# Longer score look-ahead and a denser schedule of early score units in the projection phase

A Trainium2 kernel in raw Bass, reviewed for correctness before it was run.

## The reference

~~~python
import numpy as np
import jax
import jax.numpy as jnp
def _softmax(x, axis=-1):
    return jax.nn.softmax(x, axis=axis)
def _gelu(x):
    return jax.nn.gelu(x, approximate=True)
def _silu(x):
    return jax.nn.silu(x)
def _sigmoid(x):
    return jax.nn.sigmoid(x)
def _layernorm(x, axis=-1, eps=1e-05):
    m = jnp.mean(x, axis=axis, keepdims=True)
    v = jnp.var(x, axis=axis, keepdims=True)
    return (x - m) / jnp.sqrt(v + eps)
def _scatter_add(tgt, idx, src, axis=0):
    return tgt.at[idx].add(src)
def _segment_sum(src, seg, n):
    return jax.ops.segment_sum(src, seg, n)
kernel_name = 'mk_seq_postln_d1_jaxref_r4_d491ce'
def setup_inputs(seed: int=0):
    np.random.seed(seed)
    _w = jnp.asarray
    def _L0_attn_setup():
        import jax, jax.numpy as jnp
        import numpy as np
        from math import sqrt
        D, H, B, L = (256, 16, 2, 512)
        DK = D // H
        def linear(x, w, b):
            return x @ w.T + b
        def conv1d(x, w, b, padding, groups=1):
            y = jax.lax.conv_general_dilated(x, w, window_strides=(1,), padding=(padding,), dimension_numbers=('NCH', 'OIH', 'NCH'), feature_group_count=groups)
            return y + b[None, :, None]
        key = jax.random.key(seed)
        ks = jax.random.split(key, 26)
        def n(k, shape, s=0.02):
            return jax.random.normal(k, shape, jnp.float32) * s
        return {'x': jax.random.normal(ks[0], (B, L, D), jnp.float32), 'Wq_w': n(ks[1], (D, D)), 'Wq_b': n(ks[2], (D,)), 'Wk_w': n(ks[3], (D, D)), 'Wk_b': n(ks[4], (D,)), 'Wv_w': n(ks[5], (D, D)), 'Wv_b': n(ks[6], (D,)), 'convq_w': n(ks[7], (D, D, 3)), 'convq_b': n(ks[8], (D,)), 'convk_w': n(ks[9], (D, D, 3)), 'convk_b': n(ks[10], (D,)), 'qproj_w': n(ks[11], (D, 2 * D)), 'qproj_b': n(ks[12], (D,)), 'kproj_w': n(ks[13], (D, 2 * D)), 'kproj_b': n(ks[14], (D,)), 'tau1_w': n(ks[15], (2 * D, 1, 3)), 'tau1_b': n(ks[16], (2 * D,)), 'tau2_w': n(ks[17], (H, 2 * D, 1)), 'tau2_b': n(ks[18], (H,)), 'del1_w': n(ks[19], (2 * D, 1, 3)), 'del1_b': n(ks[20], (2 * D,)), 'del2_w': n(ks[21], (H, 2 * D, 1)), 'del2_b': n(ks[22], (H,)), 'out_w': n(ks[23], (D, D)), 'out_b': n(ks[24], (D,))}
    _L0_attn_in = _L0_attn_setup()
    def _L0_ffn_setup():
        import jax, jax.numpy as jnp
        import numpy as np
        BLOCK = 32
        BETA = 4.0
        RANGE_SCALE = 0.5
        FP4_MAX = 6.0
        TINY = 1e-30
        def _fp4_round(a):
            e = jnp.clip(jnp.floor(jnp.log2(jnp.maximum(a, TINY))), 0.0, 2.0)
            step = jnp.exp2(e - 1.0)
            return jnp.round(a / step) * step
        def mxfp4_pseudo_quant(x, delta, block_size=BLOCK, beta=BETA, range_scale=RANGE_SCALE):
            shp = x.shape
            xb = x.reshape(-1, block_size)
            amax = jnp.max(jnp.abs(xb), axis=-1, keepdims=True)
            e = jnp.floor(jnp.log2(jnp.maximum(amax, TINY)))
            scale = jnp.where(amax > 0, jnp.exp2(e - 2.0), 1.0)
            d = range_scale * jnp.tanh(beta * delta)
            scale = scale * jnp.exp2(d)
            xs = xb / scale
            q = jnp.sign(xs) * _fp4_round(jnp.clip(jnp.abs(xs), 0.0, FP4_MAX))
            y = scale * (xs + jax.lax.stop_gradient(q - xs))
            return y.reshape(shp)
        key = jax.random.key(seed)
        ks = jax.random.split(key, 5)
        B, S, D_IN, D_OUT = (4, 2048, 256, 256)
        x = jax.random.normal(ks[0], (B, S, D_IN), dtype=jnp.float32)
        weight = jax.random.normal(ks[1], (D_OUT, D_IN), dtype=jnp.float32) * 0.02
        bias = jax.random.normal(ks[2], (D_OUT,), dtype=jnp.float32) * 0.02
        delta_w = jax.random.normal(ks[3], (D_OUT, D_IN // BLOCK), dtype=jnp.float32) * 0.01
        delta_act = jax.random.normal(ks[4], (1,), dtype=jnp.float32) * 0.01
        return {'x': x, 'weight': weight, 'bias': bias, 'delta_w': delta_w, 'delta_act': delta_act}
    _L0_ffn_in = _L0_ffn_setup()
    _d = {'L0_attn_x': _L0_attn_in['x'], 'L0_attn_Wq_w': _L0_attn_in['Wq_w'], 'L0_attn_Wq_b': _L0_attn_in['Wq_b'], 'L0_attn_Wk_w': _L0_attn_in['Wk_w'], 'L0_attn_Wk_b': _L0_attn_in['Wk_b'], 'L0_attn_Wv_w': _L0_attn_in['Wv_w'], 'L0_attn_Wv_b': _L0_attn_in['Wv_b'], 'L0_attn_convq_w': _L0_attn_in['convq_w'], 'L0_attn_convq_b': _L0_attn_in['convq_b'], 'L0_attn_convk_w': _L0_attn_in['convk_w'], 'L0_attn_convk_b': _L0_attn_in['convk_b'], 'L0_attn_qproj_w': _L0_attn_in['qproj_w'], 'L0_attn_qproj_b': _L0_attn_in['qproj_b'], 'L0_attn_kproj_w': _L0_attn_in['kproj_w'], 'L0_attn_kproj_b': _L0_attn_in['kproj_b'], 'L0_attn_tau1_w': _L0_attn_in['tau1_w'], 'L0_attn_tau1_b': _L0_attn_in['tau1_b'], 'L0_attn_tau2_w': _L0_attn_in['tau2_w'], 'L0_attn_tau2_b': _L0_attn_in['tau2_b'], 'L0_attn_del1_w': _L0_attn_in['del1_w'], 'L0_attn_del1_b': _L0_attn_in['del1_b'], 'L0_attn_del2_w': _L0_attn_in['del2_w'], 'L0_attn_del2_b': _L0_attn_in['del2_b'], 'L0_attn_out_w': _L0_attn_in['out_w'], 'L0_attn_out_b': _L0_attn_in['out_b'], 'L0_ffn_weight': _L0_ffn_in['weight'], 'L0_ffn_bias': _L0_ffn_in['bias'], 'L0_ffn_delta_w': _L0_ffn_in['delta_w'], 'L0_ffn_delta_act': _L0_ffn_in['delta_act']}
    _x0 = _d['L0_attn_x']
    _d['L0_attn_x'] = jax.random.normal(jax.random.fold_in(jax.random.key(seed), 1), (2, 2048, 256), dtype=_x0.dtype)
    del _x0
    return _d
def reference(L0_attn_x, L0_attn_Wq_w, L0_attn_Wq_b, L0_attn_Wk_w, L0_attn_Wk_b, L0_attn_Wv_w, L0_attn_Wv_b, L0_attn_convq_w, L0_attn_convq_b, L0_attn_convk_w, L0_attn_convk_b, L0_attn_qproj_w, L0_attn_qproj_b, L0_attn_kproj_w, L0_attn_kproj_b, L0_attn_tau1_w, L0_attn_tau1_b, L0_attn_tau2_w, L0_attn_tau2_b, L0_attn_del1_w, L0_attn_del1_b, L0_attn_del2_w, L0_attn_del2_b, L0_attn_out_w, L0_attn_out_b, L0_ffn_weight, L0_ffn_bias, L0_ffn_delta_w, L0_ffn_delta_act):
    def _L0_attn_ref(x, Wq_w, Wq_b, Wk_w, Wk_b, Wv_w, Wv_b, convq_w, convq_b, convk_w, convk_b, qproj_w, qproj_b, kproj_w, kproj_b, tau1_w, tau1_b, tau2_w, tau2_b, del1_w, del1_b, del2_w, del2_b, out_w, out_b):
        import jax, jax.numpy as jnp
        import numpy as np
        from math import sqrt
        D, H, B, L = (256, 16, 2, 512)
        DK = D // H
        def linear(x, w, b):
            return x @ w.T + b
        def conv1d(x, w, b, padding, groups=1):
            y = jax.lax.conv_general_dilated(x, w, window_strides=(1,), padding=(padding,), dimension_numbers=('NCH', 'OIH', 'NCH'), feature_group_count=groups)
            return y + b[None, :, None]
        b_, l_, _ = x.shape
        q_in = linear(x, Wq_w, Wq_b).transpose(0, 2, 1)
        Q3 = conv1d(q_in, convq_w, convq_b, (1, 1))
        Q_cat = jnp.concatenate([q_in, Q3], axis=1).transpose(0, 2, 1)
        Q = linear(Q_cat, qproj_w, qproj_b).reshape(b_, l_, H, DK).transpose(0, 2, 1, 3)
        k_in = linear(x, Wk_w, Wk_b).transpose(0, 2, 1)
        K3 = conv1d(k_in, convk_w, convk_b, (1, 1))
        K_cat = jnp.concatenate([k_in, K3], axis=1).transpose(0, 2, 1)
        K = linear(K_cat, kproj_w, kproj_b).reshape(b_, l_, H, DK).transpose(0, 2, 1, 3)
        V = linear(x, Wv_w, Wv_b).reshape(b_, l_, H, DK).transpose(0, 2, 1, 3)
        x_conv = x.transpose(0, 2, 1)
        tau = jax.nn.sigmoid(conv1d(jax.nn.gelu(conv1d(x_conv, tau1_w, tau1_b, (1, 1), groups=D), approximate=False), tau2_w, tau2_b, (0, 0)))
        delta = jax.nn.sigmoid(conv1d(jax.nn.gelu(conv1d(x_conv, del1_w, del1_b, (1, 1), groups=D), approximate=False), del2_w, del2_b, (0, 0)))
        scores = jnp.einsum('bhqd,bhkd->bhqk', Q, K) / sqrt(DK)
        scores = scores * tau[..., None] + delta[:, :, None, :]
        attn = jax.nn.softmax(scores, axis=-1)
        out = jnp.einsum('bhqk,bhkd->bhqd', attn, V)
        out = out.transpose(0, 2, 1, 3).reshape(b_, l_, D)
        return linear(out, out_w, out_b)
    def _L0_ffn_ref(x, weight, bias, delta_w, delta_act):
        import jax, jax.numpy as jnp
        import numpy as np
        BLOCK = 32
        BETA = 4.0
        RANGE_SCALE = 0.5
        FP4_MAX = 6.0
        TINY = 1e-30
        def _fp4_round(a):
            e = jnp.clip(jnp.floor(jnp.log2(jnp.maximum(a, TINY))), 0.0, 2.0)
            step = jnp.exp2(e - 1.0)
            return jnp.round(a / step) * step
        def mxfp4_pseudo_quant(x, delta, block_size=BLOCK, beta=BETA, range_scale=RANGE_SCALE):
            shp = x.shape
            xb = x.reshape(-1, block_size)
            amax = jnp.max(jnp.abs(xb), axis=-1, keepdims=True)
            e = jnp.floor(jnp.log2(jnp.maximum(amax, TINY)))
            scale = jnp.where(amax > 0, jnp.exp2(e - 2.0), 1.0)
            d = range_scale * jnp.tanh(beta * delta)
            scale = scale * jnp.exp2(d)
            xs = xb / scale
            q = jnp.sign(xs) * _fp4_round(jnp.clip(jnp.abs(xs), 0.0, FP4_MAX))
            y = scale * (xs + jax.lax.stop_gradient(q - xs))
            return y.reshape(shp)
        x_q = mxfp4_pseudo_quant(x, delta_act)
        w_q = mxfp4_pseudo_quant(weight, delta_w.reshape(-1, 1))
        return jnp.einsum('bsd,od->bso', x_q, w_q) + bias
    x = L0_attn_x
    x = _layernorm(x + _L0_attn_ref(x, L0_attn_Wq_w, L0_attn_Wq_b, L0_attn_Wk_w, L0_attn_Wk_b, L0_attn_Wv_w, L0_attn_Wv_b, L0_attn_convq_w, L0_attn_convq_b, L0_attn_convk_w, L0_attn_convk_b, L0_attn_qproj_w, L0_attn_qproj_b, L0_attn_kproj_w, L0_attn_kproj_b, L0_attn_tau1_w, L0_attn_tau1_b, L0_attn_tau2_w, L0_attn_tau2_b, L0_attn_del1_w, L0_attn_del1_b, L0_attn_del2_w, L0_attn_del2_b, L0_attn_out_w, L0_attn_out_b), axis=-1)
    x = _layernorm(x + _L0_ffn_ref(x, L0_ffn_weight, L0_ffn_bias, L0_ffn_delta_w, L0_ffn_delta_act), axis=-1)
    return x
_drawn_inputs = setup_inputs
def setup_inputs(seed=0):
    import zlib
    import numpy as np
    out = dict(_drawn_inputs(seed))
    spreads = {}
    factors = {'L0_attn_Wq_w': 8.0,
     'L0_attn_Wq_b': 8.0,
     'L0_attn_Wk_w': 8.0,
     'L0_attn_Wk_b': 64.0,
     'L0_attn_Wv_w': 8.0,
     'L0_attn_Wv_b': 4.495,
     'L0_attn_convq_w': 8.0,
     'L0_attn_convq_b': 8.0,
     'L0_attn_convk_w': 8.0,
     'L0_attn_convk_b': 200.0,
     'L0_attn_qproj_w': 8.0,
     'L0_attn_qproj_b': 8.0,
     'L0_attn_kproj_w': 8.0,
     'L0_attn_kproj_b': 200.0,
     'L0_attn_tau1_w': 25.328,
     'L0_attn_tau1_b': 32.247,
     'L0_attn_tau2_w': 22.442,
     'L0_attn_tau2_b': 63.369,
     'L0_attn_del1_w': 47.131,
     'L0_attn_del1_b': 64.0,
     'L0_attn_del2_w': 46.813,
     'L0_attn_del2_b': 200.0,
     'L0_attn_out_w': 4.512,
     'L0_ffn_bias': 2.919,
     'L0_ffn_delta_w': 3.943,
     'L0_attn_out_b': 5.136}
    for name, (base, spread) in spreads.items():
        noise = np.random.default_rng([zlib.crc32(name.encode()), seed]).standard_normal(out[name].shape)
        drawn = base * np.exp(spread * noise) if base else spread * noise
        out[name] = jnp.asarray(drawn.astype(out[name].dtype))
    for name, factor in factors.items():
        out[name] = (out[name] * factor).astype(out[name].dtype)
    return out
~~~

## The kernel before

This version passed the check below.

Parts that the change does not touch are left out, as marked.

~~~python
from contextlib import ExitStack
import concourse.bass as bass
from concourse import mybir
F32 = mybir.dt.float32
I32 = mybir.dt.int32
F32R = mybir.dt.float32r
BF16 = mybir.dt.bfloat16
ALU = mybir.AluOpType
ACT = mybir.ActivationFunctionType
AX = mybir.AxisListType
P = 128
NB, L, D = 2, 2048, 256
H, DK = 16, 16
CT = D // P
TAPS = 3
LP = L + TAPS - 1
CH = 512
NQ = L // CH
NCHUNK = NB * NQ
TT = CH // P
HG = 4
NG = NB * H // HG
NIT = NG * NQ
KT = L // P
HALF = P // 2
HH = HG // 2
K_PARTS = (0, 0, 1)
Q_PARTS = (0, 1, 0)
TERMS = len(K_PARTS)
ROW_AUG = TERMS * DK
ROW_MAX = ROW_AUG + 2
K_S = ROW_MAX
K_ST = ROW_MAX + 2
VW = DK + 1
ZW = 64
BLOCK = 32
NBLK = D // BLOCK
EPS = 1e-5
TINY = 1e-30
LN2 = 0.6931471805599453
ROOT_START = float(0x5F3759DF)
NEWTON = 3
EXPONENT = 0x7F800000
THREE = ((0, 0), (0, 1), (1, 0))
GROUP_DMAS = 2 * (TERMS + HH * TERMS + 1)
def chain(eng, sem, base=0):
    count = [0]
    def link(instruction):
        count[0] += 1
        instruction.then_inc(sem, 1)
        eng.wait_ge(sem, base + count[0])
    link.count = count
    return link
def high(eng, part, x):
    return eng.tensor_copy(part, x)
def low(eng, part, x, high_part):
    return eng.tensor_tensor(part, x, high_part.bitcast(F32), ALU.subtract)
def quantise(nc, link, v, x, n, work, scratch, small, factor):
    p2, sc, rs = small
    blocks = lambda t: t.rearrange("p n (k e) -> p (n k) e", e=BLOCK)
    wide = lambda t: t.unsqueeze(2).broadcast_to([P, n * NBLK, BLOCK])
    link(nc.vector.tensor_reduce(p2, blocks(x), AX.X, ALU.max, apply_absolute_value=True))
    link(nc.vector.tensor_scalar(p2, p2, TINY, None, ALU.max))
    link(nc.vector.tensor_scalar(p2.bitcast(I32), p2.bitcast(I32), EXPONENT, None, ALU.bitwise_and))
    if factor.shape[-1] == 1:
        link(nc.vector.tensor_scalar(sc, p2, 0.25, factor, ALU.mult, ALU.mult))
    else:
        link(nc.vector.scalar_tensor_tensor(sc, p2, 0.25, factor, ALU.mult, ALU.mult))
    link(nc.vector.reciprocal(rs, sc))
    link(nc.vector.tensor_tensor(blocks(work), blocks(x), wide(rs), ALU.mult))
    link(nc.vector.tensor_scalar(work, work, 6.0, -6.0, ALU.min, ALU.max))
    link(nc.vector.tensor_scalar(scratch.bitcast(I32), work.bitcast(I32), EXPONENT, None, ALU.bitwise_and))
    link(nc.vector.tensor_scalar(scratch, scratch, 1.0, 0.75 * 2.0**23, ALU.max, ALU.mult))
    link(nc.vector.tensor_tensor(work, work, scratch, ALU.add))
    link(nc.vector.tensor_tensor(work, work, scratch, ALU.subtract))
    return nc.vector.tensor_tensor(blocks(v), blocks(work), wide(sc), ALU.mult)
def layer_kernel(nc, t, out):
    dram = lambda name, shape, dt: nc.dram_tensor(name, shape, dt, kind="Internal").ap()
    k_parts = dram("k_parts", [2, NB, H, DK, L], F32)
    q_parts = dram("q_parts", [2, NB, H, DK, L], F32)
    delta_parts = dram("delta_parts", [2, NB, H, L], F32)
    tau_rows = dram("tau_rows", [NB, H, L], F32)
    att = dram("att", [NIT, P, CH], F32)
    z_rows = dram("z_rows", [NCHUNK, HG, HG, CH], F32)
    rz_rows = dram("rz_rows", [NCHUNK, HG, HG, CH], F32)
    with ExitStack() as top:
        def sb(ctx, name, shape, dt=F32):
            return ctx.enter_context(nc.sbuf_tensor(name, shape, dt))
        def sem(name):
            return top.enter_context(nc.semaphore(name))
        ps = top.enter_context(nc.psum_tensor("ps", [P, 8, CH], F32))
        k_set = sb(top, "k_set", [P, 2, HH, L], F32R)
        q_set = sb(top, "q_set", [P, 2, NQ, HH, CH], F32R)
        v_all = sb(top, "v_all", [P, NB * KT, H, VW])
        ident_f = sb(top, "ident_f", [P, P])
        bv_bc = sb(top, "bv_bc", [P, D])
        act_factor = sb(top, "act_factor", [P, 1])
        eps_col = sb(top, "eps_col", [P, 1])
        fd = sb(top, "fd", [P, CT, NBLK])
        ident_ready, ffn_loaded, fd_exp = sem("ident_ready"), sem("ffn_loaded"), sem("fd_exp")
        dve_chain = sem("dve_chain")
        def group_load(eng, g, done, cols=slice(0, L)):
            b, h0 = g // (H // HG), g % (H // HG) * HG
            whole = [c for c in range(NQ) if cols.start <= c * CH < cols.stop]
            chunks = slice(whole[0], whole[-1] + 1)
            for half in range(2):
                base = HALF * half
                heads = slice(h0 + HH * half, h0 + HH * (half + 1))
                for r in range(TERMS):
                    rows = slice(base + DK * r, base + DK * (r + 1))
                    eng.dma_start(k_set[rows, g % 2, :, cols].bitcast(F32),
                                  k_parts[K_PARTS[r], b, heads, :, cols].rearrange("h d l -> d h l")).then_inc(done, 16)
                    for jh in range(HH):
                        eng.dma_start(q_set[rows, g % 2, chunks, jh, :].bitcast(F32),
                                      q_parts[Q_PARTS[r], b, heads.start + jh, :, cols].rearrange("d (c l) -> d c l", l=CH)).then_inc(done, 16)
                eng.dma_start(k_set[base + ROW_AUG:base + ROW_AUG + 2, g % 2, :, cols].bitcast(F32),
                              delta_parts[:, b, heads, cols]).then_inc(done, 16)
        loads_of = lambda groups: 16 * GROUP_DMAS * (NQ + groups - 1)
        UNITS = HH * TT * NQ
        LEAD = 14
        DEFER = 2
        W_AT, FT_AT = (22, 0), (25, UNITS // 2)
        O_AT = {(28 + n, 8 * a + 5): ("o", n, a) for n in range(3) for a in range(TT)}
        items = []
        for j in range(NIT):
            for u in range(UNITS):
                items.append((j, u))
                if (j, u) == FT_AT:
                    items.append((j, "ft"))
                if (j, u) in O_AT:
                    items.append((j, O_AT[j, u]))
        FOLD_AHEAD = LEAD // 4
        FOLD_ORDER = [(qt, jh) for qt in range(TT) for jh in range(HH)]
        o_at = {u[1:]: s for s, (j, u) in enumerate(items) if (j, u) in [(k[0], v) for k, v in O_AT.items()]}
        SLOTS = 2 * KT
        s_bank = lambda s: 4 + 2 * (s % 2)
        warm_exp = sb(top, "warm_exp", [P, 1])
        mn = sb(top, "mn", [P, HG * TT])
        nm = sb(top, "nm", [P, HG * TT])
        nm_pad = sb(top, "nm_pad", [P, BLOCK], F32R)
        nm_parts = nm_pad[:].rearrange("p (a t r) -> p a t r", a=2, t=2)
        nm_rows = sb(top, "nm_rows", [P, BLOCK], F32R)
        mx_folded, nm_max, nm_high, nm_turned, rows_set = sem("mx_folded"), sem("nm_max"), sem("nm_high"), sem("nm_turned"), sem("rows_set")
        ROWS_INC = 16 * 2 * (P // BLOCK)
        mx = sb(top, "mx", [P, 2, 2, HH, TT, NQ])
        s_full, s_free = sem("s_full"), sem("s_free")
        nm_ready, group_loaded = sem("nm_ready"), sem("group_loaded")
        def rows_of(half, count):
            return slice(HALF * half, HALF * half + count)
        def place_of(j, u):
            if j == 0:
                return u % (HH * TT) // HH, u % HH, u // (HH * TT)
            return u // (HH * NQ), u // NQ % HH, u % NQ
        def s_unit(pe, s):
            j, u = items[s]
            if s >= 2:
                pe.wait_ge(s_free, s - 1)
            g = j // NQ
            qt, jh, kc = place_of(j, u)
            if j == 0 and (qt, jh) == (0, 0):
                pe.wait_ge(group_loaded, 16 * GROUP_DMAS * (kc + 1))
            if u == 0 and j % NQ == 0 and j > 0:
                pe.wait_ge(group_loaded, loads_of(g + 1))
            for half in range(2):
                r = rows_of(half, K_S)
                last = nc.tensor.matmul(ps[:, s_bank(s) + half, :], q_set[r, g % 2, j % NQ, jh, qt * P:(qt + 1) * P],
                                        k_set[r, g % 2, jh, kc * CH:(kc + 1) * CH], start=True, stop=True)
            last.then_inc(s_full, 1)
        def max_unit(dve, s):
            j, u = items[s]
            dve.wait_ge(s_full, s + 1)
            qt, jh, kc = place_of(j, u)
            b0 = s_bank(s)
            nc.vector.tensor_reduce(mx[:, j % 2, :, jh, qt, kc], ps[:, b0:b0 + 2, :], AX.X, ALU.max).then_inc(s_free, 1)
        unit_at = {(j,) + place_of(j, u): s for s, (j, u) in enumerate(items) if isinstance(u, int)}
        def fold(pool, j, n):
            qt, jh = FOLD_ORDER[n]
            done = 2 * (len(FOLD_ORDER) * j + n + 1)
            pool.wait_ge(s_free, unit_at[j, qt, jh, NQ - 1] + 1)
            rows = [((half * HH + jh) * TT + qt, mx[:, j % 2, half, jh, qt]) for half in range(2)]
            for r, parts in rows:
                nc.gpsimd.tensor_scalar(mn[:, r:r + 1], parts[:, 0:1], parts[:, 1:2], parts[:, 2:3], ALU.max, ALU.max).then_inc(mx_folded, 1)
            pool.wait_ge(mx_folded, done)
            for r, parts in rows:
                nc.gpsimd.tensor_scalar(nm[:, r:r + 1], mn[:, r:r + 1], parts[:, 3:4], -1.0, ALU.max, ALU.mult).then_inc(nm_max, 1)
        def split_max(pool, j):
            pool.wait_ge(nm_max, 2 * len(FOLD_ORDER) * (j + 1))
            if j > 0:
                pool.wait_ge(nm_turned, j)
            cols = nm[:].rearrange("p (a r) -> p a r", a=2)
            high(nc.gpsimd, nm_parts[:, :, 0], cols).then_inc(nm_high, 1)
            pool.wait_ge(nm_high, j + 1)
            low(nc.gpsimd, nm_parts[:, :, 1], cols, nm_parts[:, :, 0]).then_inc(nm_ready, 1)
        def rows_turn(dve, j):
            dve.wait_ge(nm_ready, j + 1)
            if j > 0:
                dve.wait_ge(rows_set, j * ROWS_INC)
            nc.vector.transpose(nm_rows[:].bitcast(F32), nm_pad[:].bitcast(F32)).then_inc(nm_turned, 1)
        def rows_store(sp, j):
            sp.wait_ge(nm_turned, j + 1)
            g = j // NQ
            for half in range(2):
                row = HALF * half + ROW_MAX
                rows = q_set[row:row + 2, g % 2, j % NQ].rearrange("t j (q l) -> t (j q) l", q=TT)
                for b in range(P // BLOCK):
                    first = BLOCK * b + BLOCK // 2 * half
                    sp.dma_start(rows[:, :, BLOCK * b:BLOCK * (b + 1)].bitcast(F32), nm_rows[first:first + BLOCK // 2, :].bitcast(F32)).then_inc(rows_set, 16)
        early = top.enter_context(ExitStack())
        q_sp = sb(early, "q_sp", [P, CT, 2, CH], F32R)
        k_sp = sb(early, "k_sp", [P, CT, 2, CH], F32R)
        td = sb(early, "td", [48, CH])
        d_sp = sb(early, "d_sp", [48, 2, CH], F32R)
        x_c = sb(early, "x_c", [P, 2, CT, CH + TAPS - 1])
        x_p = sb(early, "x_p", [P, 2, 2, CT, CH + TAPS - 1], F32R)
        m_p = sb(early, "m_p", [P, 2, 2, CT, TAPS, D], F32R)
        wv_t = sb(early, "wv_t", [P, CT, D])
        wv_p = sb(early, "wv_p", [P, 2, CT, D], F32R)
        side_bias = sb(early, "side_bias", [P, 2, CT, 3])
        dw_w = sb(early, "dw_w", [P, 2, CT, 2, TAPS])
        dw_b = sb(early, "dw_b", [P, 2, CT, 2])
        pw_w = sb(early, "pw_w", [P, 2, CT * 2, H])
        pw_b = sb(early, "pw_b", [48, 1])
        w_in = sb(early, "w_in", [P, 2, CT, D])
        biases = sb(early, "biases", [P, 3, 2, CT])
        da = sb(early, "da", [P, 1])
        hid = sb(early, "hid", [P, 2, CT, 2, CH])
        qx = sb(early, "qx", [P, CT, CH])
        tau_r = sb(early, "tau_r", [P, CT, CH])
        b_in, b_conv, b_proj = (biases[:, k] for k in range(3))
        v_flat = v_all[:].rearrange("p n h w -> p (n h w)")
        W_CONV, W_PROJ = 2 * CT * TAPS * D, 2 * 2 * CT * D
        conv = v_flat[:, 0:W_CONV].rearrange("p (s m t c) -> p s m t c", s=2, m=CT, t=TAPS)
        proj = v_flat[:, W_CONV:W_CONV + W_PROJ].rearrange("p (s m o) -> p s m o", s=2, m=2 * CT)
        d_t = v_flat[:, W_CONV + W_PROJ:2 * W_CONV + W_PROJ].rearrange("p (s c t o) -> p s c t o", s=2, c=CT, t=TAPS)
        x_loaded = [sem(f"x_loaded{p}") for p in range(2)]
        x_high, x_ready = sem("x_high"), sem("x_ready")
        wv_loaded, wv_high, dw_loaded = sem("wv_loaded"), sem("wv_high"), sem("dw_loaded")
        wv_ready = sem("wv_ready")
        w_loaded = [sem(f"w_loaded{s}") for s in "qk"]
        w_in_loaded = sem("w_in_loaded")
        d_full, d_out = sem("d_full"), sem("d_out")
        m_full, m_out = sem("m_full"), sem("m_out")
        beta_full, bias_set, fd_tanh = sem("beta_full"), sem("bias_set"), sem("fd_tanh")
        fd_loaded, ones_set = sem("fd_loaded"), sem("ones_set")
        mid_ready, tap_done, conv_done, gelu_done = sem("mid_ready"), sem("tap_done"), sem("conv_done"), sem("gelu_done")
        td_full, td_ready = sem("td_full"), sem("td_ready")
        d_high, d_split = sem("d_high"), sem("d_split")
        k_full, k_high, k_split = sem("k_full"), sem("k_high"), sem("k_split")
        q_full, q_evac, q_high, q_split = sem("q_full"), sem("q_evac"), sem("q_high"), sem("q_split")
        v_full, v_evac = sem("v_full"), sem("v_evac")
        k_stored, q_stored = sem("k_stored"), sem("q_stored")
        d_stored, tau_stored, tau_loaded = sem("d_stored"), sem("tau_stored"), sem("tau_loaded")
        N_DW = 8
        v_bank = lambda n, v: 5 if (n, v) == (0, 1) else 2
        TD_BANK = 3
        COMBOS = [(k, c, r) for c in range(CT) for r in range(2) for k in range(2)]
        PAIR_AT = lambda *places: [2 * int(p in places) for p in range(15)]
        PRE_STEP = {2: PAIR_AT(10, 14)} | {n: PAIR_AT(6, 10, 14) for n in range(3, 7)} | {7: PAIR_AT(0, 2, 4, 6, 8, 10, 12)}
        DVE_PLACES = ((0, 1, 2), (3, 4, 5), (6,), (7, 8, 9), (10,), (11, 12, 13), (14,))
        pre_at, PRE = {}, 0
        for n, counts in PRE_STEP.items():
            for place, count in enumerate(counts):
                pre_at[n, place] = range(PRE, PRE + count)
                PRE += count
        def edges(n):
            q = n % NQ
            cols = [(0, slice(1 if q == 0 else 0, CH - 1 if q == NQ - 1 else CH))]
            if q == 0:
                cols.append((1, slice(0, 1)))
            if q == NQ - 1:
                cols.append((2, slice(CH - 1, CH)))
            return cols
        def x_load(eng, n):
            b, lo = n // NQ, n % NQ * CH
            eng.dma_start(x_c[:, n % 2], t["x_t"][:, :, b, lo:lo + CH + TAPS - 1].rearrange("c p l -> p c l")).then_inc(x_loaded[n % 2], 16)
        with nc.Block() as block:
            @block.sync
            def _(sp):
                def store_parts(dst, src, n, o, done):
                    b, lo = n // NQ, n % NQ * CH
                    sp.dma_start(dst[:, b, 2 * HG * o:2 * HG * (o + 1), :, lo:lo + CH].rearrange("t h d l -> (h d) t l"),
                                 src[:, o].bitcast(F32)).then_inc(done, 16)
                for s in (1, 0):
                    side = "qk"[s]
                    sp.dma_start(proj[:, s, CT:], t[f"proj{side}"].rearrange("(a p) o -> p a o", p=P)[:, CT:]).then_inc(w_loaded[s], 16)
                    sp.dma_start(conv[:, s], t[f"conv{side}"].rearrange("(a p) t c -> p a t c", p=P)).then_inc(w_loaded[s], 16)
                    sp.dma_start(proj[:, s, :CT], t[f"proj{side}"].rearrange("(a p) o -> p a o", p=P)[:, :CT]).then_inc(w_in_loaded, 16)
                    sp.dma_start(w_in[:, s], t[f"w{side}"].rearrange("(a p) i -> p a i", p=P)).then_inc(w_in_loaded, 16)
                sp.dma_start(biases[:], t["biases"]).then_inc(w_in_loaded, 16)
                x_load(sp, 0)
                sp.dma_start(wv_t[:], t["wv"].rearrange("(a p) o -> p a o", p=P)).then_inc(wv_loaded, 16)
                sp.dma_start(bv_bc[:], t["bv"].partition_broadcast(P)).then_inc(wv_loaded, 16)
                x_load(sp, 1)
                for n in range(NCHUNK):
                    b, lo = n // NQ, n % NQ * CH
                    if n + 2 < NCHUNK:
                        sp.wait_ge(conv_done, 8 * n + 8)
                        sp.wait_ge(x_ready, n + 1)
                        x_load(sp, n + 2)
                    sp.wait_ge(td_ready, n + 1)
                    sp.dma_start(tau_rows[b, :, lo:lo + CH], td[0:H, :]).then_inc(tau_stored, 16)
                    sp.wait_ge(tau_stored, 16 * (n + 1))
                    if n > 0:
                        sp.wait_ge(q_evac, CT * n)
                    for o in range(CT):
                        src = tau_rows[b, 2 * HG * o:2 * HG * (o + 1), lo:lo + CH].unsqueeze(1).broadcast_to([2 * HG, DK, CH])
                        sp.dma_start(tau_r[:, o], src).then_inc(tau_loaded, 16)
                    if 0 < n <= NQ:
                        sp.wait_ge(k_stored, 16 * CT * n)
                        sp.wait_ge(q_stored, 16 * CT * n)
                        sp.wait_ge(d_stored, 16 * n)
                        if n > 1:
                            sp.wait_ge(group_loaded, 16 * GROUP_DMAS * (n - 1))
                        group_load(sp, 0, group_loaded, slice((n - 1) * CH, n * CH))
                    for o in range(CT):
                        sp.wait_ge(k_split, CT * n + o + 1)
                        store_parts(k_parts, k_sp, n, o, k_stored)
                    if n == NCHUNK - 1:
                        rows_store(sp, 0)
                    sp.wait_ge(d_split, n + 1)
                    sp.dma_start(delta_parts[:, b, :, lo:lo + CH].rearrange("t h l -> h t l"), d_sp[32:32 + H].bitcast(F32)).then_inc(d_stored, 16)
                    for o in range(CT):
                        sp.wait_ge(q_split, CT * n + o + 1)
                        store_parts(q_parts, q_sp, n, o, q_stored)
            @block.gpsimd
            def _(pool):
                nc.gpsimd.memset(ident_f[:], 0.0).then_inc(ident_ready, 1)
                nc.gpsimd.memset(eps_col[:], EPS).then_inc(ident_ready, 1)
                pool.wait_ge(ident_ready, 2)
                nc.gpsimd.affine_select(out=ident_f[:], in_=ident_f[:], compare_op=ALU.not_equal, fill=1.0, base=0,
                                        pattern=[[-1, P]], channel_multiplier=1).then_inc(ident_ready, 1)
                def split_low(n):
                    pool.wait_ge(x_high, n + 1)
                    low(nc.gpsimd, x_p[:, n % 2, 1], x_c[:, n % 2], x_p[:, n % 2, 0]).then_inc(x_ready, 1)
                    pool.wait_ge(x_ready, n + 1)
                for n, ones in enumerate((k_set[:].bitcast(F32), q_set[:].bitcast(F32), v_all[:, :, :, DK:VW])):
                    if n == 2:
                        split_low(0)
                        pool.wait_ge(beta_full, 2)
                    nc.gpsimd.memset(ones, 1.0).then_inc(ones_set, 1)
                    pool.wait_ge(ones_set, n + 1)
                for n in range(NCHUNK):
                    if n + 1 < NCHUNK:
                        split_low(n + 1)
                    if n == NCHUNK - 1:
                        for group in range(len(FOLD_ORDER)):
                            fold(pool, 0, group)
                        split_max(pool, 0)
                        pool.wait_ge(nm_ready, 1)
                    pool.wait_ge(d_high, n + 1)
                    low(nc.gpsimd, d_sp[32:32 + H, 1], td[32:32 + H], d_sp[32:32 + H, 0]).then_inc(d_split, 1)
                    pool.wait_ge(d_split, n + 1)
                    for o in range(CT):
                        pool.wait_ge(q_high, CT * n + o + 1)
                        low(nc.gpsimd, q_sp[:, o, 1], qx[:, o], q_sp[:, o, 0]).then_inc(q_split, 1)
                        pool.wait_ge(q_split, CT * n + o + 1)
            @block.scalar
            def _(act):
                act.dma_start(fd[:], t["ffn_dw"].rearrange("(a p) k -> p a k", p=P)).then_inc(fd_loaded, 16)
                act.dma_start(da[:], t["ffn_da"].partition_broadcast(P)).then_inc(fd_loaded, 16)
                for k, name in enumerate(("tau", "del")):
                    act.dma_start(dw_w[:, k], t[f"{name}1w"].rearrange("(a p) r t -> p a r t", p=P)).then_inc(dw_loaded, 16)
                    act.dma_start(dw_b[:, k], t[f"{name}1b"].rearrange("(a p) r -> p a r", p=P)).then_inc(dw_loaded, 16)
                    act.dma_start(pw_w[:, k], t[f"{name}2w"].rearrange("p (j h) -> p j h", h=H)).then_inc(dw_loaded, 16)
                    act.dma_start(pw_b[32 * k:32 * k + H, :], t[f"{name}2b"].unsqueeze(1)).then_inc(dw_loaded, 16)
                act.wait_ge(fd_loaded, 32)
                nc.scalar.activation(fd[:], fd[:], ACT.Tanh, scale=4.0).then_inc(fd_tanh, 1)
                nc.scalar.activation(da[:], da[:], ACT.Tanh, scale=4.0).then_inc(fd_tanh, 1)
                act.wait_ge(fd_tanh, 2)
                nc.scalar.activation(fd[:], fd[:], ACT.Exp, scale=0.5 * LN2).then_inc(fd_exp, 1)
                nc.scalar.activation(act_factor[:], da[:], ACT.Exp, scale=0.5 * LN2).then_inc(fd_exp, 1)
                def split_high(n):
                    act.wait_ge(x_loaded[n % 2], 16 * (n // 2 + 1))
                    if n >= 2:
                        act.wait_ge(q_full, CT * (n - 1))
                    nc.scalar.activation(x_p[:, n % 2, 0], x_c[:, n % 2], ACT.Copy).then_inc(x_high, 1)
                def middle(n, js):
                    act.wait_ge(x_loaded[n % 2], 16 * (n // 2 + 1))
                    for j in js:
                        k, c, r = COMBOS[j]
                        nc.scalar.activation(hid[:, k, c, r], x_c[:, n % 2, c, 1:1 + CH],
                                             ACT.Identity, bias=dw_b[:, k, c, r:r + 1], scale=dw_w[:, k, c, r, 1:2]).then_inc(mid_ready, 1)
                def gelu(n):
                    for j, (k, c, r) in enumerate(COMBOS):
                        act.wait_ge(conv_done, 8 * n + j + 1)
                        nc.scalar.activation(hid[:, k, c, r], hid[:, k, c, r], ACT.Gelu).then_inc(gelu_done, 1)
                def k_highs(n, o):
                    act.wait_ge(k_full, CT * n + o + 1)
                    if n > 0:
                        act.wait_ge(k_stored, 16 * CT * n)
                    for which, cols in edges(n):
                        last = nc.scalar.activation(k_sp[:, o, 0, cols], ps[:, o, cols], ACT.Identity, bias=side_bias[:, 1, o, which:which + 1])
                    last.then_inc(k_high, 1)
                act.wait_ge(dw_loaded, 16 * N_DW)
                split_high(0)
                middle(0, range(8))
                gelu(0)
                act.wait_ge(bias_set, 1)
                for o in range(CT):
                    k_highs(0, o)
                for n in range(NCHUNK):
                    act.wait_ge(td_full, n + 1)
                    if n > 0:
                        act.wait_ge(tau_stored, 16 * n)
                        act.wait_ge(d_split, n)
                    nc.scalar.activation(td[0:H, :], ps[0:H, TD_BANK, :], ACT.Sigmoid, bias=pw_b[0:H, :])
                    nc.scalar.activation(td[32:32 + H, :], ps[32:32 + H, TD_BANK, :], ACT.Sigmoid, bias=pw_b[32:32 + H, :]).then_inc(td_ready, 1)
                    if n + 1 < NCHUNK:
                        middle(n + 1, range(4))
                    if n > 0:
                        k_highs(n, 0)
                    if n + 1 < NCHUNK:
                        middle(n + 1, range(4, 8))
                    if n > 0:
                        k_highs(n, 1)
                    act.wait_ge(td_ready, n + 1)
                    if n > 0:
                        act.wait_ge(d_stored, 16 * n)
                    nc.scalar.activation(d_sp[32:32 + H, 0], td[32:32 + H, :], ACT.Copy).then_inc(d_high, 1)
                    if n + 1 < NCHUNK:
                        split_high(n + 1)
                        gelu(n + 1)
                    for o in range(CT):
                        act.wait_ge(q_evac, CT * n + o + 1)
                        if n > 0:
                            act.wait_ge(q_stored, 16 * CT * n)
                        nc.scalar.activation(q_sp[:, o, 0], qx[:, o], ACT.Copy).then_inc(q_high, 1)
                nc.scalar.activation(warm_exp[:], eps_col[:], ACT.Exp)
            @block.vector
            def _(dve):
                def tap(n, which, js):
                    for j in js:
                        k, c, r = COMBOS[j]
                        y_ = hid[:, k, c, r]
                        dve.wait_ge(mid_ready if which == 0 else tap_done, 8 * n + j + 1)
                        nc.vector.scalar_tensor_tensor(y_, x_c[:, n % 2, c, which:which + CH], dw_w[:, k, c, r, which:which + 1], y_, ALU.mult, ALU.add
                                                       ).then_inc(tap_done if which == 0 else conv_done, 1)
                def k_lows(n, o):
                    dve.wait_ge(k_high, CT * n + o + 1)
                    for which, cols in edges(n):
                        last = nc.vector.scalar_tensor_tensor(k_sp[:, o, 1, cols], ps[:, o, cols], side_bias[:, 1, o, which:which + 1],
                                                              k_sp[:, o, 0, cols].bitcast(F32), ALU.add, ALU.subtract)
                    last.then_inc(k_split, 1)
                def v_bias(n, v):
                    dve.wait_ge(v_full, 2 * n + v + 1)
                    if n == 0:
                        dve.wait_ge(ones_set, 3)
                    nc.vector.tensor_tensor(
                        v_all[:, n * TT + 2 * v:n * TT + 2 * v + 2, :, 0:DK], ps[:, v_bank(n, v), :].rearrange("p (a h d) -> p a h d", a=2, h=H),
                        bv_bc[:].rearrange("p (h d) -> p h d", h=H).unsqueeze(1).broadcast_to([P, 2, H, DK]), ALU.add).then_inc(v_evac, 1)
                def q_scale(n, o):
                    dve.wait_ge(q_full, CT * n + o + 1)
                    dve.wait_ge(tau_loaded, 32 * (n + 1))
                    if n > 0:
                        dve.wait_ge(q_split, CT * n)
                    for which, cols in edges(n):
                        last = nc.vector.scalar_tensor_tensor(qx[:, o, cols], ps[:, o, cols], side_bias[:, 0, o, which:which + 1],
                                                              tau_r[:, o, cols], ALU.add, ALU.mult)
# ... lines 459 to 645 left out
        CD = TT * D
# ... lines 647 to 652 left out
        A_INC = 16 * (HG + CT)
        Z_SETS = ((0, NQ), (NQ, NQ + 2), (NQ + 2, NQ + 3), (NQ + 3, NCHUNK))
# ... lines 655 to 678 left out
        with ExitStack() as s3:
# ... lines 680 to 686 left out
            EARLY, BY_DVE = 3, 5
# ... lines 688 to 710 left out
            AHEAD = 2
            E_BUFS = 4
            ST_BUFS = 3
# ... lines 714 to 726 left out
            TILES = KT * HG
            Z_AT = NIT // NB
            LAST = (NIT - 1) * KT
            PROJECT_AT = {x0 + a: (n, a) for n, x0 in ((3, LAST - 3), (4, LAST + 1), (5, LAST + 10)) for a in range(TT)}
            PVW = CH // 2
            st_bank = lambda n: 1 + n % ST_BUFS
            with nc.Block() as block:
                @block.tensor
                def _(pe):
# ... lines 736 to 840 left out
                    for i in range(NIT):
                        goal = items.index((i + 2, LEAD)) if i + 2 < NIT else len(items)
                        due = goal - issued
                        slots = SLOTS * 5 // 8 if i == NIT - 2 else SLOTS
# ... lines 845 to 930 left out
                def _(dve):
# ... lines 932 to 964 left out
                    W_STEP = 6
# ... lines 966 to 1243 left out
def kernel(**inputs):
# ... lines 1245 to 1267 left out
    t = {k[3:]: nc.dram_tensor(k, v.shape, mybir.dt.from_np(v.dtype), kind="ExternalInput").ap() for k, v in arrays.items()}
    out = nc.dram_tensor("out", (NB * L, D), F32, kind="ExternalOutput").ap()
# ... lines 1270 to 1273 left out
~~~

## The change

The first pass over the attention scores, which only finds row maxima, runs ahead of the main attention loop. The change raises that look-ahead from 14 to 18 units. To fill it, more first-pass units are placed in the projection steps: steps 4 to 6 get a fourth pair at place 3, and step 7 gets an eighth pair at place 14. That brings the early total to 50 units, exactly all of query tile 0 plus 18 units of tile 1.

~~~diff
--- before.py
+++ after.py
@@ -116,9 +116,9 @@
                 eng.dma_start(k_set[base + ROW_AUG:base + ROW_AUG + 2, g % 2, :, cols].bitcast(F32),
                               delta_parts[:, b, heads, cols]).then_inc(done, 16)
         loads_of = lambda groups: 16 * GROUP_DMAS * (NQ + groups - 1)
         UNITS = HH * TT * NQ
-        LEAD = 14
+        LEAD = 18
         DEFER = 2
         W_AT, FT_AT = (22, 0), (25, UNITS // 2)
         O_AT = {(28 + n, 8 * a + 5): ("o", n, a) for n in range(3) for a in range(TT)}
         items = []
@@ -254,9 +254,9 @@
         v_bank = lambda n, v: 5 if (n, v) == (0, 1) else 2
         TD_BANK = 3
         COMBOS = [(k, c, r) for c in range(CT) for r in range(2) for k in range(2)]
         PAIR_AT = lambda *places: [2 * int(p in places) for p in range(15)]
-        PRE_STEP = {2: PAIR_AT(10, 14)} | {n: PAIR_AT(6, 10, 14) for n in range(3, 7)} | {7: PAIR_AT(0, 2, 4, 6, 8, 10, 12)}
+        PRE_STEP = {2: PAIR_AT(10, 14), 3: PAIR_AT(6, 10, 14), 7: PAIR_AT(0, 2, 4, 6, 8, 10, 12, 14)} | {n: PAIR_AT(3, 6, 10, 14) for n in range(4, 7)}
         DVE_PLACES = ((0, 1, 2), (3, 4, 5), (6,), (7, 8, 9), (10,), (11, 12, 13), (14,))
         pre_at, PRE = {}, 0
         for n, counts in PRE_STEP.items():
             for place, count in enumerate(counts):
~~~

## The check

The check is the build for the chip, then a run in the instruction-level simulator with its race detector on. The run must end, and the outputs must be finite and agree with the reference within bounds. The ways it can end:

A. it passes
B. a data race: two accesses to the same memory (SBUF, PSUM or DRAM) that nothing orders, a PSUM bank conflict among them
C. a semaphore race: a wait that different increments can meet, or an increment or clear that is not ordered with a wait and can change what the wait sees
D. deadlock or hang: instructions wait on each other for ever, whether the build finds the cycle, the simulator stops, or the run times out
E. NaN or inf turns up in an output or on the way
F. wrong values: finite, but they differ from the reference by more than the check allows
G. a read of memory that was never written or still holds another tile's data, or an access out of bounds
H. the build refuses the kernel: no space, an operand or instruction that the hardware rules do not allow, or a check of the builder such as low-precision accumulation
I. the chip stops the program with an error

## The review, before the run

**Constants.** `UNITS` is 2·4·4 = 32, `NIT` is 32 and `NCHUNK` is 8. The early part of `items` is therefore (0,0..31) followed by (1,0..).

**Unit counts.** The old table gives 4 + 4·6 + 14 = 42 units. The new one gives 4 + 6 + 3·8 + 16 = 50 = 32 + `LEAD`. The total is consistent.

**Order of numbering (least trusted).** Units are numbered by `for n, counts in PRE_STEP.items()`, with `pre_at[n, place] = range(PRE, PRE + count)`. This follows the dictionary's insertion order, not the step number.
- The old expression joined `{2}`, `{3..6}` and `{7}`, so it iterated 2, 3, 4, 5, 6, 7.
- The new expression is `{2: ..., 3: ..., 7: ...} | {n: ... for n in range(4, 7)}`. A union keeps the left keys first, so it iterates 2, 3, 7, 4, 5, 6. No sort appears between the table and the loop.

The resulting numbers are:
- step 2: units 0–3
- step 3: units 4–9
- step 7: units 10–25
- step 4: units 26–33
- step 5: units 34–41
- step 6: units 42–49

The step loop runs 0 to 7 in time, so after step 3 the next unit at `pre_at[4, 3]` is 26, not 10. The loops that consume `pre_at` are not shown. The natural use passes each number to `s_unit` on the tensor engine and to `max_unit` on the vector engine.

**Semaphores at that place.** `s_unit(pe, 26)` runs `pe.wait_ge(s_free, s - 1)`, which needs `s_free` ≥ 25. Only `max_unit` is shown raising `s_free`, once per unit, so after units 0–9 it can be at most 10.

The vector engine's next `max_unit(dve, 26)` runs `dve.wait_ge(s_full, s + 1)`, which needs 27. `s_full` is 10, and only the matmul now blocked can raise it. Each engine waits on the other, and both streams are in order. The missing units 10–25 sit behind this point, in step 7.

The stall then spreads. The later projections of chunk 4 do not finish, so the scalar, pool and sync engines stop at their own waits. No output is written.

**Would anything fail earlier?** Steps 0–3 have the same places and unit numbers as before, so no new access precedes the stall. Unit 26 has qt=1, jh=0, kc=3 and therefore skips the `group_loaded` wait. It would read `k_set` chunk 3 too early, but the `s_free` wait comes first and never opens.

**The schedule as intended, in step order.**
- Chunk loads: `group_load` brings chunk n−1 at step n. Units 8, 16 and 24, which open kc 1, 2 and 3, would fall in steps 3, 4 and 5, so each has its data in time.
- PSUM: `s_bank` alternates bank pairs 4/5 and 6/7, and the `s - 1` wait guards reuse. This is safe in numerical order.
- `mx`: it is double-buffered on `j % 2`. Tile i+2 overwrites tile i's half, whose fold belongs to the previous iteration and is followed by `nm_ready` and `rows_turn` on the vector engine.
- `k_set` and `q_set`: they alternate on `g % 2`. A lead of 18 stays inside the already started tile j+2, so it reaches no further group than a lead of 14 did.
- `FOLD_AHEAD` becomes 4, and 18 < 32, so `items.index((i + 2, LEAD))` still exists.
- Place 14 is inside `range(15)`, and place 3 is in `DVE_PLACES`.
- No shape, dtype or arithmetic changes, so numerics are not at risk.

**Remaining doubt.** A hidden consumer could use only the lengths of the ranges, or a hidden assertion could refuse the order at build time.

Chances: A 4%, B 1%, C 1%, D 91%, E 0.5%, F 0.5%, G 1%, H 1%, I 0%.

Forecast: D.

## The result

The version deadlocked.

~~~text
DeadlockException: Deadlock detected!
simulate(): machine quiescent with 53 timeline(s) still parked — deadlock:
  core 0 I-1231: parked on SemWait { wait: SyncWait { sync_type: semaphore, id: 109, ant_name: Some("s_full"), wait_mode: sem_ge_imm, wait_value: Some(27), wait_reg: None }, receive_overhead_ns: 7 }
  core 0 I-1233: parked on DeviceAcquire { device: Engine { engine: DVE, component: WAIT_STAGE }, role: OTHER, parts: DeviceParts { mask: 65535, mode: 0 } }
  core 0 I-1235: parked on DeviceAcquire { device: Engine { engine: DVE, component: WAIT_STAGE }, role: OTHER, parts: DeviceParts { mask: 65535, mode: 0 } }
  core 0 I-1236: parked on DeviceAcquire { device: Engine { engine: DVE, component: WAIT_STAGE }, role: OTHER, parts: DeviceParts { mask: 65535, mode: 0 } }
  core 0 I-1238: parked on DeviceAcquire { device: Engine { engine: DVE, component: WAIT_STAGE }, role: OTHER, parts: DeviceParts { mask: 65535, mode: 0 } }
  core 0 I-1240: parked on DeviceAcquire { device: Engine { engine: DVE, component: WAIT_STAGE }, role: OTHER, parts: DeviceParts { mask: 65535, mode: 0 } }
  core 0 I-1242: parked on DeviceAcquire { device: Engine { engine: DVE, component: WAIT_STAGE }, role: OTHER, parts: DeviceParts { mask: 65535, mode: 0 } }
  core 0 I-1244: parked on DeviceAcquire { device: Engine { engine: DVE, component: WAIT_STAGE }, role: OTHER, parts: DeviceParts { mask: 65535, mode: 0 } }
  core 0 I-1246: parked on DeviceAcquire { device: Engine { engine: DVE, component: WAIT_STAGE }, role: OTHER, parts: DeviceParts { mask: 65535, mode: 0 } }
  core 0 I-1254: parked on DeviceAcquire { device: Engine { engine: DVE, component: ISSUE_QUEUE }, role: OTHER, parts: DeviceParts { mask: 65535, mode: 0 } }
  core 0 I-2102: parked on DeviceAcquire { device: Engine { engine: PE, component: WAIT_STAGE }, role: OTHER, parts: DeviceParts { mask: 65535, mode: 0 } }
  core 0 I-2102: parked on SemWait { wait: SyncWait { sync_type: semaphore, id: 110, ant_name: Some("s_free"), wait_mode: sem_ge_imm, wait_value: Some(25), wait_reg: None }, receive_overhead_ns: 29 }
  core 0 I-2103: parked on DeviceAcquire { device: Engine { engine: PE, component: WAIT_STAGE }, role: OTHER, parts: DeviceParts { mask: 65535, mode: 0 } }
  core 0 I-2105: parked on DeviceAcquire { device: Engine { engine: PE, component: WAIT_STAGE }, role: OTHER, parts: DeviceParts { mask: 65535, mode: 0 } }
  core 0 I-2106: parked on DeviceAcquire { device: Engine { engine: PE, component: WAIT_STAGE }, role: OTHER, parts: DeviceParts { mask
~~~

## The repair

A later version passed the same check. Against the failing version:

~~~diff
--- before.py
+++ after.py
@@ -249,19 +249,19 @@
         q_full, q_evac, q_high, q_split = sem("q_full"), sem("q_evac"), sem("q_high"), sem("q_split")
         v_full, v_evac = sem("v_full"), sem("v_evac")
         k_stored, q_stored = sem("k_stored"), sem("q_stored")
         d_stored, tau_stored, tau_loaded = sem("d_stored"), sem("tau_stored"), sem("tau_loaded")
         N_DW = 8
         v_bank = lambda n, v: 5 if (n, v) == (0, 1) else 2
         TD_BANK = 3
         COMBOS = [(k, c, r) for c in range(CT) for r in range(2) for k in range(2)]
         PAIR_AT = lambda *places: [2 * int(p in places) for p in range(15)]
-        PRE_STEP = {2: PAIR_AT(10, 14), 3: PAIR_AT(6, 10, 14), 7: PAIR_AT(0, 2, 4, 6, 8, 10, 12, 14)} | {n: PAIR_AT(3, 6, 10, 14) for n in range(4, 7)}
+        PRE_STEP = {2: PAIR_AT(10, 14), 3: PAIR_AT(6, 10, 14)} | {n: PAIR_AT(3, 6, 10, 14) for n in range(4, 7)} | {7: PAIR_AT(0, 2, 4, 6, 8, 10, 12, 14)}
         DVE_PLACES = ((0, 1, 2), (3, 4, 5), (6,), (7, 8, 9), (10,), (11, 12, 13), (14,))
         pre_at, PRE = {}, 0
         for n, counts in PRE_STEP.items():
             for place, count in enumerate(counts):
                 pre_at[n, place] = range(PRE, PRE + count)
                 PRE += count
         def edges(n):
             q = n % NQ
             cols = [(0, slice(1 if q == 0 else 0, CH - 1 if q == NQ - 1 else CH))]
~~~

## Why

The fault is the order of keys in the new table: `PRE_STEP = {2: PAIR_AT(10, 14), 3: PAIR_AT(6, 10, 14), 7: PAIR_AT(0, 2, 4, 6, 8, 10, 12, 14)} | {n: PAIR_AT(3, 6, 10, 14) for n in range(4, 7)}`. A dictionary union keeps the left operand's keys first, so it iterates 2, 3, 7, 4, 5, 6. The old table iterated 2 to 7 in order.

The loop `for n, counts in PRE_STEP.items():` hands out unit numbers in that order with `range(PRE, PRE + count)`. Step 2 gets 0–3, step 3 gets 4–9, step 7 gets 10–25, step 4 gets 26–33, step 5 gets 34–41 and step 6 gets 42–49. The total of 50 is still 32 + `LEAD`, so a check of the sum sees nothing.

The steps still run in time from 0 to 7. After units 0–9 in steps 2 and 3, the next units in the streams are those of step 4, at place 3, which begin with 26.

On the tensor engine, `s_unit` for s = 26 first runs `pe.wait_ge(s_free, s - 1)`, which asks for 25. Only after that wait come the matmuls whose last one does `last.then_inc(s_full, 1)`. On the vector engine, `max_unit` for s = 26 first runs `dve.wait_ge(s_full, s + 1)`, which asks for 27. Only after that wait comes the `tensor_reduce` that does `.then_inc(s_free, 1)`.

Ten units done leave each counter at 10. The tensor engine waits for reductions that stand behind the vector engine's own wait. The vector engine waits for matmuls that stand behind the tensor engine's wait. Units 10–25, which would raise the counts, lie later in both streams, in step 7.

The message shows just this pair: I-1231 parked on `s_full` with `wait_value: Some(27)`, and I-2102 parked on `s_free` with `wait_value: Some(25)`. Both values give s = 26. The other printed entries are parked on `DeviceAcquire` for the wait stage or issue queue of those same two engines; one is a second entry of I-2102 itself, and the rest have higher ids than their engine's parked wait.

The repair changes one line. It puts key 7 in a third dictionary after the one for 4 to 6, so iteration is 2 to 7 again. Step 4 then gets 10–17, step 5 gets 18–25, step 6 gets 26–33 and step 7 gets 34–49. At every place the number equals the units issued before it, so each wait on `s_free` and `s_full` can be met.

This cures the cause; no wait is weakened or removed. `LEAD = 18`, the added place 3 and the added place 14 are kept unchanged in the passing version, so none of them is at fault. Sorting the keys where `pre_at` is built, for example over `sorted(PRE_STEP.items())`, should have the same effect (not run).

The right order matters beyond the counts. Unit 24 carries the `group_loaded` wait for the last key chunk, and in the failing table it falls in step 7, after units 26 and up that use that chunk. Had the score semaphores let unit 26 through, it would have lacked that guard; the run stopped before it could show this.

The evidence does not show the call sites of `pre_at`, which are left out. The message is cut short of its 53 entries, so where the scalar, pool and sync engines stood is not known.

## On a chip

A chip would hang too (not run): both waits ask for counts that only instructions behind them in the two engines' streams can supply. This rests on the code and on the Trainium skill's page "Debugging Trainium Hangs", which lists an unsatisfiable set of semaphore waits as a cause of kernel hangs.

## The review in hindsight

The review was right in letter and cause. The deciding step was to expand the union by hand, "so it iterates 2, 3, 7, 4, 5, 6", and then to number the units and put them beside the order of the steps in time.

It then took the first unit out of place, 26, through both waits and got 25 and 27, the two values in the message. It also saw that `s_unit` would skip the `group_loaded` wait there and closed that suspicion with the earlier `s_free` wait.

One place claims more than was visible: the `mx` line says the fold of tile i "belongs to the previous iteration and is followed by `nm_ready` and `rows_turn`", while the main loop's calls are left out. It had no bearing on the forecast.

## What to carry to other kernels

When a table is turned into running numbers by iterating a dictionary, the order of insertion is part of the schedule; after an edit to a literal or a union, write out the keys in iteration order beside the order in which the steps run. A total that still comes out right does not show that the numbers rise in program order. Where waits are computed from such a number, as `s - 1` and `s + 1` are here, take the first number that jumps and compare both waits with the increments issued before it.
